# Routing one-hot construction regrouped in fp16 quads, last weight-reciprocal moved, expert output weighting pipelined one step later on the Vector engine

A Trainium2 kernel in raw Bass, reviewed for correctness before it was run.

## The reference

~~~python
import numpy as np
import jax
import jax.numpy as jnp
def _softmax(x, axis=-1):
    return jax.nn.softmax(x, axis=axis)
def _gelu(x):
    return jax.nn.gelu(x, approximate=True)
def _silu(x):
    return jax.nn.silu(x)
def _sigmoid(x):
    return jax.nn.sigmoid(x)
def _layernorm(x, axis=-1, eps=1e-05):
    m = jnp.mean(x, axis=axis, keepdims=True)
    v = jnp.var(x, axis=axis, keepdims=True)
    return (x - m) / jnp.sqrt(v + eps)
def _scatter_add(tgt, idx, src, axis=0):
    return tgt.at[idx].add(src)
def _segment_sum(src, seg, n):
    return jax.ops.segment_sum(src, seg, n)
kernel_name = 'mk_flamingo_gated_d1_seqx_r8_572e47'
def setup_inputs(seed: int=0):
    np.random.seed(seed)
    _w = jnp.asarray
    def _rec_inputs():
        import jax
        import jax.numpy as jnp
        _rk = jax.random.key(seed)
        x = 7.22e-05 + 1 * jax.random.normal(jax.random.fold_in(_rk, 1), (8, 256, 128), jnp.float32)
        _lenS = 256 - jax.random.randint(jax.random.fold_in(_rk, 7), (8,), 0, max(1, 256 // 4) + 1, jnp.int32)
        _lenS2 = 256 - jax.random.randint(jax.random.fold_in(_rk, 8), (8,), 0, max(1, 256 // 4) + 1, jnp.int32)
        _ctx_1024P = jax.random.normal(jax.random.fold_in(_rk, 11), (8, 16, 128), jnp.float32)
        _ctx_1024c = jax.random.dirichlet(jax.random.fold_in(_rk, 511), 0.3 * jnp.ones((16,), jnp.float32), (8, 256))
        _ctx_1024t = jnp.einsum('bsk,bkd->bsd', _ctx_1024c, _ctx_1024P)
        _ctx_1024t = _ctx_1024t * jax.lax.rsqrt(jnp.mean(jnp.square(_ctx_1024t)) + 1e-12) * 0.953939
        ctx_1024 = 4.13588e-05 + 0.999923 * (_ctx_1024t + 0.3 * jax.random.normal(jax.random.fold_in(_rk, 611), (8, 256, 128), jnp.float32))
        _g = jax.random.normal(jax.random.fold_in(_rk, 9001), (2, 1), jnp.float32)
        _g = jnp.sign(_g) * jnp.maximum(jnp.abs(_g), 1.0) + (_g == 0) * 1.0
        g_xattn = _g[0]
        g_ffn = _g[1]
        return (x, ctx_1024, g_xattn, g_ffn)
    x, ctx_1024, g_xattn, g_ffn = _rec_inputs()
    def _L0_xattn_setup():
        import jax, jax.numpy as jnp
        import numpy as np
        B, S, D = (4, 256, 128)
        key = jax.random.key(seed)
        ks = jax.random.split(key, 10)
        sc = 1.0 / np.sqrt(D)
        return {'x': jax.random.normal(ks[0], (B, S, D), dtype=jnp.float32), 'y': jax.random.normal(ks[1], (B, S, D), dtype=jnp.float32), 'Wq': jax.random.normal(ks[2], (D, D), dtype=jnp.float32) * sc, 'bq': jnp.zeros((D,), dtype=jnp.float32), 'Wk': jax.random.normal(ks[3], (D, D), dtype=jnp.float32) * sc, 'bk': jnp.zeros((D,), dtype=jnp.float32), 'Wv': jax.random.normal(ks[4], (D, D), dtype=jnp.float32) * sc, 'bv': jnp.zeros((D,), dtype=jnp.float32), 'Wr': jax.random.normal(ks[5], (D, D), dtype=jnp.float32) * sc, 'br': jnp.zeros((D,), dtype=jnp.float32)}
    _L0_xattn_all = _L0_xattn_setup()
    _L0_xattn_in = {k: v for k, v in _L0_xattn_all.items() if k in ('Wq', 'bq', 'Wk', 'bk', 'Wv', 'bv', 'Wr', 'br')}
    del _L0_xattn_all
    def _L0_ffn_setup():
        import jax, jax.numpy as jnp
        import numpy as np
        E = 8
        TOP_K = 2
        B, S, D = (2, 512, 128)
        H = 512
        CAPACITY = 256
        def _moe(x, Wg, W1, b1, W2, b2):
            b, s, d = x.shape
            xf = x.reshape(b * s, d)
            logits = xf.astype(jnp.float32) @ Wg.astype(jnp.float32)
            probs = jax.nn.softmax(logits, axis=-1)
            vals, idx = jax.lax.top_k(probs, TOP_K)
            w = vals / (jnp.sum(vals, axis=-1, keepdims=True) + 1e-09)
            counts = jnp.zeros((E,), dtype=jnp.int32)
            combine = jnp.zeros((b * s, E), dtype=jnp.float32)
            for k in range(TOP_K):
                oh = jax.nn.one_hot(idx[:, k], E, dtype=jnp.int32)
                pos = jnp.cumsum(oh, axis=0) - 1 + counts[None, :]
                keep = (oh == 1) & (pos < CAPACITY)
                counts = counts + jnp.sum(keep.astype(jnp.int32), axis=0)
                combine = combine + w[:, k][:, None] * keep.astype(jnp.float32)
            out = jnp.zeros_like(xf)
            for e in range(E):
                h = jax.nn.gelu(xf @ W1[e] + b1[e])
                ye = h @ W2[e] + b2[e]
                out = out + combine[:, e][:, None].astype(xf.dtype) * ye
            return out.reshape(b, s, d)
        key = jax.random.key(seed)
        k0, k1, k2, k3 = jax.random.split(key, 4)
        return {'x': jax.random.normal(k0, (B, S, D), dtype=jnp.float32), 'Wg': jax.random.normal(k1, (D, E), dtype=jnp.float32) * 0.02, 'W1': jax.random.normal(k2, (E, D, H), dtype=jnp.float32) * 0.02, 'b1': jnp.zeros((E, H), dtype=jnp.float32), 'W2': jax.random.normal(k3, (E, H, D), dtype=jnp.float32) * 0.02, 'b2': jnp.zeros((E, D), dtype=jnp.float32)}
    _L0_ffn_all = _L0_ffn_setup()
    _L0_ffn_in = {k: v for k, v in _L0_ffn_all.items() if k in ('Wg', 'W1', 'b1', 'W2', 'b2')}
    del _L0_ffn_all
    return {'x': x, 'ctx_1024': ctx_1024, 'g_xattn': g_xattn, 'g_ffn': g_ffn, 'L0_xattn_Wq': _L0_xattn_in['Wq'], 'L0_xattn_bq': _L0_xattn_in['bq'], 'L0_xattn_Wk': _L0_xattn_in['Wk'], 'L0_xattn_bk': _L0_xattn_in['bk'], 'L0_xattn_Wv': _L0_xattn_in['Wv'], 'L0_xattn_bv': _L0_xattn_in['bv'], 'L0_xattn_Wr': _L0_xattn_in['Wr'], 'L0_xattn_br': _L0_xattn_in['br'], 'L0_ffn_Wg': _L0_ffn_in['Wg'], 'L0_ffn_W1': _L0_ffn_in['W1'], 'L0_ffn_b1': _L0_ffn_in['b1'], 'L0_ffn_W2': _L0_ffn_in['W2'], 'L0_ffn_b2': _L0_ffn_in['b2']}
def reference(x, ctx_1024, g_xattn, g_ffn, L0_xattn_Wq, L0_xattn_bq, L0_xattn_Wk, L0_xattn_bk, L0_xattn_Wv, L0_xattn_bv, L0_xattn_Wr, L0_xattn_br, L0_ffn_Wg, L0_ffn_W1, L0_ffn_b1, L0_ffn_W2, L0_ffn_b2):
    import jax
    import jax.numpy as jnp
    def _L0_xattn_ref(x, y, Wq, bq, Wk, bk, Wv, bv, Wr, br):
        import jax, jax.numpy as jnp
        import numpy as np
        B, S, D = (4, 256, 128)
        Q = jnp.einsum('bsd,de->bse', x, Wq) + bq
        K = jnp.einsum('bsd,de->bse', y, Wk) + bk
        V = jnp.einsum('bsd,de->bse', y, Wv) + bv
        K_hat = jnp.cos(jnp.einsum('bsd,dr->bsr', K, Wr) + br)
        scores = jnp.einsum('bqr,bkr->bqk', Q, K_hat)
        probs = jax.nn.softmax(scores, axis=-1)
        return jnp.einsum('bqk,bkd->bqd', probs, V)
    def _L0_ffn_ref(x, Wg, W1, b1, W2, b2):
        import jax, jax.numpy as jnp
        import numpy as np
        E = 8
        TOP_K = 2
        B, S, D = (2, 512, 128)
        H = 512
        CAPACITY = 256
        def _moe(x, Wg, W1, b1, W2, b2):
            b, s, d = x.shape
            xf = x.reshape(b * s, d)
            logits = xf.astype(jnp.float32) @ Wg.astype(jnp.float32)
            probs = jax.nn.softmax(logits, axis=-1)
            vals, idx = jax.lax.top_k(probs, TOP_K)
            w = vals / (jnp.sum(vals, axis=-1, keepdims=True) + 1e-09)
            counts = jnp.zeros((E,), dtype=jnp.int32)
            combine = jnp.zeros((b * s, E), dtype=jnp.float32)
            for k in range(TOP_K):
                oh = jax.nn.one_hot(idx[:, k], E, dtype=jnp.int32)
                pos = jnp.cumsum(oh, axis=0) - 1 + counts[None, :]
                keep = (oh == 1) & (pos < CAPACITY)
                counts = counts + jnp.sum(keep.astype(jnp.int32), axis=0)
                combine = combine + w[:, k][:, None] * keep.astype(jnp.float32)
            out = jnp.zeros_like(xf)
            for e in range(E):
                h = jax.nn.gelu(xf @ W1[e] + b1[e])
                ye = h @ W2[e] + b2[e]
                out = out + combine[:, e][:, None].astype(xf.dtype) * ye
            return out.reshape(b, s, d)
        return _moe(x, Wg, W1, b1, W2, b2)
    x = x + jnp.tanh(g_xattn[0]) * _L0_xattn_ref(_layernorm(x, axis=-1), ctx_1024, L0_xattn_Wq, L0_xattn_bq, L0_xattn_Wk, L0_xattn_bk, L0_xattn_Wv, L0_xattn_bv, L0_xattn_Wr, L0_xattn_br)
    x = x + jnp.tanh(g_ffn[0]) * _L0_ffn_ref(_layernorm(x, axis=-1), L0_ffn_Wg, L0_ffn_W1, L0_ffn_b1, L0_ffn_W2, L0_ffn_b2)
    return x
_drawn_inputs = setup_inputs
def setup_inputs(seed=0):
    import zlib
    import numpy as np
    out = dict(_drawn_inputs(seed))
    spreads = {'L0_xattn_bq': (0.0, 0.1),
     'L0_xattn_bk': (0.0, 0.1),
     'L0_xattn_bv': (0.0, 0.1),
     'L0_xattn_br': (0.0, 0.1),
     'L0_ffn_b1': (0.0, 0.8),
     'L0_ffn_b2': (0.0, 0.1)}
    factors = {'L0_ffn_W1': 2.681}
    for name, (base, spread) in spreads.items():
        noise = np.random.default_rng([zlib.crc32(name.encode()), seed]).standard_normal(out[name].shape)
        drawn = base * np.exp(spread * noise) if base else spread * noise
        out[name] = jnp.asarray(drawn.astype(out[name].dtype))
    for name, factor in factors.items():
        out[name] = (out[name] * factor).astype(out[name].dtype)
    return out
~~~

## The kernel before

This version passed the check below.

Parts that the change does not touch are left out, as marked.

~~~python
from contextlib import ExitStack
import numpy as np
import concourse.bass as bass
from concourse import mybir
F32 = mybir.dt.float32
F16 = mybir.dt.float16
I32 = mybir.dt.int32
U32 = mybir.dt.uint32
ALU = mybir.AluOpType
ACT = mybir.ActivationFunctionType
AX = mybir.AxisListType
P = 128
CAPACITY = 256
TOP_K = 2
LN_EPS = 1e-5
WEIGHT_EPS = 1e-9
TWO_PI = 6.283185307179586
SIN_SCALE = 6.283185
ROUND_MAGIC = 12582912.0
def build(nc, x, ctxT, gates_in, key_pack, proj_pack, bv, W1, W2, b2, out, x2_rows):
    B, S, D = x.shape
    E, _, H = W1.shape
    N = B * S
    T = N // P
    TB = S // P
    GT = 4
    G = T // GT
    GB = GT // TB
    C = H // P
    SLOT_TILES = E * CAPACITY // P
    ST = CAPACITY // P
    ROW = D + E
    CONSTS = 10
    ROUTE_GROUPS = ((0, 3), (3, 6), (6, 7), (7, 8))
    PAD = CAPACITY
    assert D == P and TB == 2 and ST == 2 and N <= 2048
    x_rows = x.rearrange("b s d -> (b s) d")
    ctx = ExitStack()
    with ctx:
        def sb(name, shape, dt=F32):
            return ctx.enter_context(nc.sbuf_tensor(name, shape, dt))
        def sem(name):
            return ctx.enter_context(nc.semaphore(name))
        bank = [ctx.enter_context(nc.psum_tensor(f"bank{i}", [P, 512], F32)) for i in range(8)]
        ident = sb("ident", [P, P])
        tri = sb("tri", [P, P], F16)
        ones = sb("ones", [P, P], F16)
        lane_iota = sb("lane_iota", [P, P], F16)
        tile_iota = sb("tile_iota", [P, SLOT_TILES], F16)
        expert_iota = sb("expert_iota", [P, E], F16)
        token_no = sb("token_no", [P, T])
        pad_row = sb("pad_row", [P, SLOT_TILES])
        neg_half = sb("neg_half", [P, 8])
        zeros = sb("zeros", [P, 2 * ROW])
        BQ, BK, BR = E * C, E * C + 1, E * C + 2
        keys_in = sb("keys_in", [P, 2 * P + BR + 1])
        wkT, wr, bias_cols = keys_in[:, 0:P], keys_in[:, P:2 * P], keys_in[:, 2 * P:]
        projs_in = sb("projs_in", [P, 2 * P + E])
        wv, wq, wg = projs_in[:, 0:P], projs_in[:, P:2 * P], projs_in[:, 2 * P:]
        bv_all = sb("bv_all", [P, D])
        b2_all = sb("b2_all", [P, E, D])
        gates = sb("gates", [P, 2])
        tgates = sb("tgates", [P, 2])
        gated_bv = sb("gated_bv", [P, D])
        wkr = sb("wkr", [P, P])
        turn0 = sb("turn0", [P, 1])
        turn = sb("turn", [P, 1])
        w1 = sb("w1", [P, E, H])
        w2 = sb("w2", [P, E, C, D])
        x_in = sb("x_in", [P, T, D])
        yT = sb("yT", [P, N])
        stats1 = sb("stats1", [P, T, 6])
        mv1 = sb("mv1", [P, T, 2])
        rstd1 = sb("rstd1", [P, T])
        xn = sb("xn", [P, 2, GT, D])
        xnT = sb("xnT", [P, 2, GT * P])
        qT = sb("qT", [P, N])
        turns = sb("turns", [P, 2, GT * P])
        whole = sb("whole", [P, 2, GT * P])
        frac = sb("frac", [P, 2, GT * P])
        khatT = sb("khatT", [P, N])
        v = sb("v", [P, T, D])
        neg_max = sb("neg_max", [P, B, TB])
        den = sb("den", [P, B, TB])
        rden = sb("rden", [P, B, TB])
        centred = sb("centred", [P, TB, D])
        probs = sb("probs", [P, 2, TB, S])
        probsT = sb("probsT", [P, 2, TB, S])
        x1 = sb("x1", [P, T, D])
        stats2 = sb("stats2", [P, T, 6])
        mv2 = sb("mv2", [P, T, 2])
        rstd2 = sb("rstd2", [P, T])
        rows = sb("rows", [P, T, ROW])
        x2T = sb("x2T", [P, 2, TB * P])
        top = sb("top", [P, T, 8])
        top_at = sb("top_at", [P, T, 8], U32)
        top_diff = sb("top_diff", [P, T, 8])
        top_exp = sb("top_exp", [P, T, 8])
        exp_sum = sb("exp_sum", [P, T])
        w_den = sb("w_den", [P, T])
        w_top = sb("w_top", [P, T, TOP_K])
        onehot = sb("onehot", [P, T, TOP_K, E], F16)
        before = sb("before", [P, T + 1, TOP_K * E], F16)
        comb0 = sb("comb0", [P, T, E])
        comb1 = sb("comb1", [P, T, E])
        picked = sb("picked", [P, T * TOP_K, E])
        pos = sb("pos", [P, T * TOP_K])
        kept1 = sb("kept1", [P, E])
        picked1 = sb("picked1", [P, T, E])
        shift1 = sb("shift1", [P, T])
        upper = sb("upper", [P, T * TOP_K])
        over = sb("over", [P, T * TOP_K])
        lane = sb("lane", [P, T * TOP_K])
        slot_tile = sb("slot_tile", [P, T * TOP_K])
        lane_hot = sb("lane_hot", [P, T * TOP_K, P], F16)
        tile_hot = sb("tile_hot", [P, T * TOP_K, SLOT_TILES], F16)
        gather_at = sb("gather_at", [P, SLOT_TILES], I32)
        scatter_at = sb("scatter_at", [P, SLOT_TILES], I32)
        empty = sb("empty", [P, SLOT_TILES])
        empty_row = sb("empty_row", [P, SLOT_TILES])
        xe = sb("xe", [P, SLOT_TILES, ROW])
        xeT = sb("xeT", [P, 2, CAPACITY])
        hid = sb("hid", [P, 2, C, CAPACITY])
        yb = sb("yb", [P, 2, ST, D])
        ys = sb("ys", [P, 2, ST, D])
        y_loaded = [sem(f"y_loaded{g}") for g in range(G)]
        x_loaded = [sem(f"x_loaded{g}") for g in range(G)]
        keys_loaded, projs_loaded = sem("keys_loaded"), sem("projs_loaded")
        gates_loaded = sem("gates_loaded")
        bv_loaded = sem("bv_loaded")
        b2_loaded = sem("b2_loaded")
        w1_loaded = [sem(f"w1_loaded{i}") for i in range(4)]
        w2_loaded = [sem(f"w2_loaded{i}") for i in range(4)]
        pool_step = sem("pool_step")
        consts_ready = sem("consts_ready")
        zeros_ready = sem("zeros_ready")
        wkr_psum, wkr_ready, turn_psum, turn0_ready, turn_ready = (sem("wkr_psum"), sem("wkr_ready"), sem("turn_psum"),
                                                                   sem("turn0_ready"), sem("turn_ready"))
        xT_psum, xT_ready = sem("xT_psum"), sem("xT_ready")
        stats1_ready, mv1_ready, var1_ready, rstd1_ready, xn_ready = (sem("stats1_ready"), sem("mv1_ready"),
                                                                      sem("var1_ready"), sem("rstd1_ready"), sem("xn_ready"))
        z_psum, turns_ready, whole_ready, frac_ready, khat_ready = (sem("z_psum"), sem("turns_ready"), sem("whole_ready"),
                                                                    sem("frac_ready"), sem("khat_ready"))
        v_psum, v_ready, q_psum, q_ready = sem("v_psum"), sem("v_ready"), sem("q_psum"), sem("q_ready")
        tanh_ready, gated_bv_ready, xb_ready = sem("tanh_ready"), sem("gated_bv_ready"), sem("xb_ready")
        scores_psum, max_ready, probs_ready = sem("scores_psum"), sem("max_ready"), sem("probs_ready")
        probsT_psum, probsT_ready, pv_psum = sem("probsT_psum"), sem("probsT_ready"), sem("pv_psum")
        rden_ready, centred_ready, x1_ready = sem("rden_ready"), sem("centred_ready"), sem("x1_ready")
        stats2_ready, mv2_ready, var2_ready, rstd2_ready, x2_ready = (sem("stats2_ready"), sem("mv2_ready"),
# ... lines 150 to 156 left out
        x1_stored, rows_stored, pads_stored = sem("x1_stored"), sem("rows_stored"), sem("pads_stored")
        cum_psum, route_step = sem("cum_psum"), sem("route_step")
        lane_hot_ready, table_psum = sem("lane_hot_ready"), sem("table_psum")
        gather_at_ready, scatter_at_ready = sem("gather_at_ready"), sem("scatter_at_ready")
        gathered = [sem(f"gathered{e}") for e in range(E)]
# ... lines 162 to 173 left out
        logits_ps = logits_bank[:, 0:TB * E].rearrange("p (h e) -> p h e", h=TB)
        cum_ps = cum_bank[:, 0:T * TOP_K * E]
        kept_ps = cum_bank[:, T * TOP_K * E:T * TOP_K * E + E]
        table_ps = table_bank[:, 0:SLOT_TILES]
        block = ctx.enter_context(nc.Block())
        @block.sync
        def _(sp):
# ... lines 181 to 188 left out
            def load_ctx(g):
                cols = slice(g * GT * P, (g + 1) * GT * P)
                sp.dma_start(yT[:, cols], ctxT[:, cols]).then_inc(y_loaded[g], 16)
            for g in range(G):
# ... lines 193 to 196 left out
            for i in range(4):
                es = slice(i * E // 4, (i + 1) * E // 4)
                sp.dma_start(w1[:, es, :], W1[es].rearrange("e d h -> d e h")).then_inc(w1_loaded[i], 16)
                for e in range(i * E // 4, (i + 1) * E // 4):
                    sp.dma_start(w2[:, e, :, :], W2[e].rearrange("(c p) d -> p c d", p=P)).then_inc(w2_loaded[i], 16)
            sp.wait_ge(zeros_ready, 1)
            sp.dma_start(x2_rows[0:1, :], zeros[0:1, 0:ROW]).then_inc(pads_stored, 16)
            sp.dma_start(out[0:PAD, :].rearrange("(t p) d -> p t d", p=P),
                         zeros[:, 0:PAD // P * D].rearrange("p (t d) -> p t d", d=D)).then_inc(pads_stored, 16)
            for b in range(B):
                ts = slice(b * TB, (b + 1) * TB)
                sp.wait_ge(x1_ready, b + 1)
                sp.dma_start(out[PAD + b * S:PAD + (b + 1) * S, :].rearrange("(t p) d -> p t d", p=P),
                             x1[:, ts, :]).then_inc(x1_stored, 16)
                if b >= 1:
                    store_rows(b - 1)
            store_rows(B - 1)
            sp.wait_ge(x1_stored, 16 * B)
            sp.wait_ge(pads_stored, 32)
            sp.wait_ge(scattered, 16 * SLOT_TILES)
        @block.gpsimd
        def _(pool):
            pool.memset(ident[:, :], 0.0).then_inc(pool_step, 1)
            pool.memset(tri[:, :], 1.0).then_inc(pool_step, 1)
            pool.memset(ones[:, :], 1.0).then_inc(consts_ready, 1)
            pool.memset(neg_half[:, :], -0.5).then_inc(consts_ready, 1)
            pool.wait_ge(pool_step, 2)
            pool.affine_select(out=ident[:, :], in_=ident[:, :], compare_op=ALU.not_equal, fill=1.0, base=0,
                               pattern=[[-1, P]], channel_multiplier=1).then_inc(consts_ready, 1)
            pool.affine_select(out=tri[:, :], in_=tri[:, :], compare_op=ALU.is_ge, fill=0.0, base=0,
                               pattern=[[1, P]], channel_multiplier=-1).then_inc(consts_ready, 1)
            pool.memset(before[:, 0, :], 0.0).then_inc(consts_ready, 1)
            small = dict(allow_small_or_imprecise_dtypes=True)
            pool.iota(lane_iota[:, :], [[1, P]], base=1, channel_multiplier=0, **small).then_inc(consts_ready, 1)
            pool.iota(tile_iota[:, :], [[1, SLOT_TILES]], base=0, channel_multiplier=0, **small).then_inc(consts_ready, 1)
            pool.iota(expert_iota[:, :], [[1, E]], base=0, channel_multiplier=0, **small).then_inc(consts_ready, 1)
            pool.iota(token_no[:, :], [[P, T]], base=1, channel_multiplier=1, **small).then_inc(consts_ready, 1)
            pool.iota(pad_row[:, :].rearrange("p (e s) -> p e s", s=ST), [[0, E], [P, ST]], base=-(PAD - 1),
                      channel_multiplier=1, **small).then_inc(consts_ready, 1)
            pool.memset(zeros[:, :], 0.0).then_inc(zeros_ready, 1)
            def inv_std(mv, rstd, t0, n, var_sem, rstd_sem, k):
                pool.tensor_scalar(rstd[:, t0:t0 + n], mv[:, t0:t0 + n, 1], LN_EPS, None, ALU.add).then_inc(var_sem, 1)
                pool.wait_ge(var_sem, k)
                pool.tensor_tensor(rstd[:, t0:t0 + n], rstd[:, t0:t0 + n], neg_half[:, 0:n], ALU.pow).then_inc(rstd_sem, 1)
                pool.wait_ge(rstd_sem, k)
            def inv_std1(g):
                pool.wait_ge(mv1_ready, g + 1)
                inv_std(mv1, rstd1, g * GT, GT, var1_ready, rstd1_ready, g + 1)
            def fraction(g):
                if g >= 2:
                    pool.wait_ge(khat_ready, g - 1)
                pool.wait_ge(whole_ready, g + 1)
                pool.tensor_tensor(frac[:, g % 2, :], turns[:, g % 2, :], whole[:, g % 2, :],
                                   ALU.subtract).then_inc(frac_ready, 1)
            def add_bv(g):
                pool.wait_ge(xn_ready, g + 1)
                ts = slice(g * GT, (g + 1) * GT)
                pool.tensor_tensor(x_in[:, ts, :], x_in[:, ts, :],
                                   gated_bv[:, :].unsqueeze(1).broadcast_to([P, GT, D]), ALU.add).then_inc(xb_ready, 1)
            inv_std1(0)
            inv_std1(1)
            fraction(0)
            inv_std1(2)
            fraction(1)
            inv_std1(3)
            fraction(2)
            fraction(3)
            pool.wait_ge(tanh_ready, 1)
            pool.wait_ge(bv_loaded, 16)
            pool.tensor_scalar(gated_bv[:, :], bv_all[:, :], tgates[:, 0:1], None, ALU.mult).then_inc(gated_bv_ready, 1)
            pool.wait_ge(gated_bv_ready, 1)
            add_bv(0)
            def norm2(b):
                pool.wait_ge(mv2_ready, b + 1)
                inv_std(mv2, rstd2, b * TB, TB, var2_ready, rstd2_ready, b + 1)
                if b == B - 1:
                    return
                ts = slice(b * TB, (b + 1) * TB)
                if b:
                    pool.wait_ge(x2_ready, b)
                pool.tensor_tensor(centred[:, :, :], x1[:, ts, :], mv2[:, ts, 0:1].broadcast_to([P, TB, D]),
                                   ALU.subtract).then_inc(centred_ready, 1)
                pool.wait_ge(centred_ready, b + 1)
                pool.tensor_tensor(rows[:, ts, 0:D], centred[:, :, :], rstd2[:, ts].unsqueeze(2).broadcast_to([P, TB, D]),
                                   ALU.mult).then_inc(x2_ready, 1)
            def count(b):
                pool.wait_ge(onehot_ready, b + 1)
# ... lines 284 to 288 left out
            def gaps(i):
                b0, b1 = ROUTE_GROUPS[i]
                ts, n = slice(b0 * TB, b1 * TB), (b1 - b0) * TB
                pool.wait_ge(top_ready, b1)
                pool.tensor_tensor(top_diff[:, ts, :], top[:, ts, :], top[:, ts, 0:1].broadcast_to([P, n, 8]),
                                   ALU.subtract).then_inc(diff_ready, 1)
            def weights(i):
                b0, b1 = ROUTE_GROUPS[i]
                ts, n = slice(b0 * TB, b1 * TB), (b1 - b0) * TB
                k = 4 * i
                pool.wait_ge(w_rec_ready, i + 1)
                pool.tensor_tensor(w_top[:, ts, 0], w_den[:, ts], tgates[:, 1:2].broadcast_to([P, n]),
                                   ALU.mult).then_inc(weight_step, 1)
                pool.wait_ge(weight_step, k + 1)
                pool.tensor_tensor(w_top[:, ts, 1], w_top[:, ts, 0], top_exp[:, ts, 1], ALU.mult).then_inc(weight_step, 1)
                pool.tensor_tensor(comb0[:, ts, :], onehot[:, ts, 0, :], w_top[:, ts, 0:1].broadcast_to([P, n, E]),
                                   ALU.mult).then_inc(weight_step, 1)
                pool.wait_ge(weight_step, k + 3)
                pool.tensor_tensor(comb1[:, ts, :], onehot[:, ts, 1, :], w_top[:, ts, 1:2].broadcast_to([P, n, E]),
                                   ALU.mult).then_inc(weight_step, 1)
                pool.wait_ge(weight_step, k + 4)
                pool.tensor_tensor(rows[:, ts, D:ROW], comb0[:, ts, :], comb1[:, ts, :], ALU.add)\
                    .then_inc(comb_ready, b1 - b0)
            for s in range(B + 4):
                if 1 <= s <= B:
# ... lines 314 to 316 left out
                if 3 <= s < B + 3:
                    count(s - 3)
                for i, (b0, b1) in enumerate(ROUTE_GROUPS):
                    if s == b1 + 2:
                        gaps(i)
                    if s == b1 + 3:
                        weights(i)
            def gather(j):
# ... lines 325 to 327 left out
            AHEAD = 4 * ST
# ... lines 329 to 335 left out
            for e in range(E):
# ... lines 337 to 339 left out
                for j in range(e * ST, (e + 1) * ST):
                    pool.indirect_dma_start(out=out[:, :],
                                            out_offset=bass.IndirectOffsetOnAxis(ap=scatter_at[:, j:j + 1], axis=0),
                                            in_=ys[:, e % 2, j % ST, :], in_offset=None,
                                            compute_op=ALU.add).then_inc(scattered, 16)
                for j in range(e * ST + AHEAD, min((e + 1) * ST + AHEAD, SLOT_TILES)):
                    gather(j)
        @block.scalar
        def _(act):
# ... lines 349 to 392 left out
            for s in range(B + 4):
# ... lines 394 to 406 left out
                if s < B:
# ... lines 408 to 410 left out
                    for h in range(TB):
                        act.activation(probs[:, s % 2, h, :], scores_bank[s % 2][:, h * S:(h + 1) * S], ACT.Exp,
                                       bias=neg_max[:, s, h:h + 1], accum_out=den[:, s, h:h + 1]).then_inc(probs_ready, 1)
                for i, (b0, b1) in enumerate(ROUTE_GROUPS):
                    if s == b1 + 3:
                        ts = slice(b0 * TB, b1 * TB)
                        act.wait_ge(diff_ready, i + 1)
                        act.activation(top_exp[:, ts, :], top_diff[:, ts, :], ACT.Exp).then_inc(exp_ready, 1)
# ... lines 419 to 429 left out
        def _(pe):
            def turn_x(g):
                if g == 0:
                    pe.wait_ge(consts_ready, CONSTS)
                pe.wait_ge(xn_ready, g + 1)
                if g:
# ... lines 436 to 501 left out
                    b = s - 3
                    pe.wait_ge(x2_ready, b + 1)
                    if b:
                        pe.wait_ge(x2T_ready, b)
                    for h in range(TB):
                        last = pe.transpose(x2T_bank[:, h * P:(h + 1) * P], rows[:, b * TB + h, 0:D], ident[:, :])
                    last.then_inc(x2T_psum, 1)
                if 1 <= s <= B:
                    b = s - 1
                    pe.wait_ge(probsT_ready, b + 1)
                    pe.wait_ge(v_ready, b // GB + 1)
                    if b:
                        pe.wait_ge(x1_ready, b)
                    for h in range(TB):
                        for k in range(TB):
                            last = pe.matmul(pv_bank[:, h * D:(h + 1) * D], probsT[:, b % 2, k, h * P:(h + 1) * P],
                                             v[:, b * TB + k, :], start=(k == 0), stop=(k == TB - 1))
                    last.then_inc(pv_psum, 1)
                if 3 <= s:
                    b = s - 3
                    pe.wait_ge(x2T_ready, b + 1)
                    if b:
                        pe.wait_ge(top_at_ready, b)
                    for h in range(TB):
                        last = pe.matmul(logits_ps[:, h, :], x2T[:, b % 2, h * P:(h + 1) * P], wg,
                                         start=True, stop=True)
                    last.then_inc(logits_psum, 1)
            pe.wait_ge(before_ready, T)
            pe.matmul(cum_ps, tri[:, :], onehot[:, :, :, :].rearrange("p t k e -> p (t k e)"), start=True, stop=False)
            pe.matmul(cum_ps, ones[:, :], before[:, 0:T, :].rearrange("p t c -> p (t c)"), start=False, stop=True)
            pe.matmul(kept_ps, ones[:, :], before[:, T, 0:E], start=True, stop=True).then_inc(cum_psum, 1)
            for n in range(T * TOP_K):
                pe.wait_ge(lane_hot_ready, n + 1)
                last = pe.matmul(table_ps, lane_hot[:, n, :], tile_hot[:, n, :], start=(n == 0), stop=(n == T * TOP_K - 1))
            last.then_inc(table_psum, 1)
            def turn_xe(e):
                pe.wait_ge(gathered[e], 16 * ST)
                if e >= 2:
                    pe.wait_ge(xeT_ready, e - 1)
                for h in range(ST):
                    last = pe.transpose(xeT_bank[e % 2][:, h * P:(h + 1) * P], xe[:, e * ST + h, 0:D], ident[:, :])
                last.then_inc(xeT_psum, 1)
            def up(e):
                if e % 2 == 0:
                    pe.wait_ge(w1_loaded[e // 2], 16)
                pe.wait_ge(xeT_ready, e + 1)
                for c in range(C):
                    if e >= 2 and c % 2 == 0:
                        pe.wait_ge(hid_ready, (e - 2) * (C // 2) + c // 2 + 1)
                    last = pe.matmul(up_bank[e % 2][c // 2][:, c % 2 * CAPACITY:(c % 2 + 1) * CAPACITY],
                                     w1[:, e, c * P:(c + 1) * P], xeT[:, e % 2, :], start=True, stop=True)
                    if c % 2:
                        last.then_inc(up_psum, 1)
            def down(e):
                if e % 2 == 0:
                    pe.wait_ge(w2_loaded[e // 2], 32)
                pe.wait_ge(hid_ready, (e + 1) * (C // 2))
                if e >= 2:
                    pe.wait_ge(yb_ready, e - 1)
                else:
                    pe.wait_ge(scatter_at_ready, 1)
                for h in range(ST):
                    for c in range(C):
                        last = pe.matmul(down_bank[e % 2][:, h * D:(h + 1) * D], hid[:, e % 2, c, h * P:(h + 1) * P],
                                         w2[:, e, c, :], start=(c == 0), stop=(c == C - 1))
                last.then_inc(down_psum, 1)
            turn_xe(0)
# ... lines 569 to 576 left out
        def _(dve):
# ... lines 578 to 588 left out
            def normalise(g):
# ... lines 590 to 592 left out
                for i in range(GT):
                    t = g * GT + i
                    last = dve.tensor_scalar(xn[:, g % 2, i, :], x_in[:, t, :], mv1[:, t, 0:1], rstd1[:, t:t + 1],
                                             ALU.subtract, ALU.mult)
                last.then_inc(xn_ready, 1)
            def round_turns(g):
# ... lines 599 to 607 left out
            dve.wait_ge(wkr_psum, 1)
            dve.tensor_scalar(wkr[:, :], xT_bank[:, 0:P], 1.0 / TWO_PI, None, ALU.mult).then_inc(wkr_ready, 1)
            dve.wait_ge(turn_psum, 1)
            dve.tensor_scalar(turn0[:, :], q_bank[:, 0:1], bias_cols[:, BR:BR + 1], None, ALU.add).then_inc(turn0_ready, 1)
            dve.wait_ge(turn0_ready, 1)
            dve.tensor_scalar(turn[:, :], turn0[:, :], 1.0 / TWO_PI, 0.25, ALU.mult, ALU.add).then_inc(turn_ready, 1)
            stats_x(0)
            stats_x(1)
# ... lines 616 to 633 left out
            def residual(b):
# ... lines 635 to 637 left out
                for h in range(TB):
                    t = b * TB + h
                    last = dve.scalar_tensor_tensor(out=x1[:, t, :], in0=pv_bank[:, h * D:(h + 1) * D],
                                                    scalar=rden[:, b, h:h + 1], in1=x_in[:, t, :],
                                                    op0=ALU.mult, op1=ALU.add)
                last.then_inc(x1_ready, 1)
            def route_top(b):
# ... lines 645 to 653 left out
            def route_onehot(b):
                ts = slice(b * TB, (b + 1) * TB)
                dve.wait_ge(top_at_ready, b + 1)
                dve.tensor_tensor(onehot[:, ts, :, :],
                                  expert_iota[:, :].unsqueeze(1).unsqueeze(1).broadcast_to([P, TB, TOP_K, E]),
                                  top_at[:, ts, 0:TOP_K].unsqueeze(3).broadcast_to([P, TB, TOP_K, E]),
                                  ALU.is_equal).then_inc(onehot_ready, 1)
            def weight_recip(i):
                b0, b1 = ROUTE_GROUPS[i]
                ts = slice(b0 * TB, b1 * TB)
                dve.wait_ge(exp_ready, i + 1)
                dve.tensor_reduce(exp_sum[:, ts], top_exp[:, ts, :], AX.X, ALU.add).then_inc(exp_sum_ready, 1)
                dve.wait_ge(exp_sum_ready, i + 1)
                dve.scalar_tensor_tensor(out=w_den[:, ts], in0=exp_sum[:, ts], scalar=WEIGHT_EPS, in1=top_exp[:, ts, 1],
                                         op0=ALU.mult, op1=ALU.add).then_inc(w_den_ready, 1)
                dve.wait_ge(w_den_ready, 2 * i + 1)
                dve.tensor_scalar(w_den[:, ts], w_den[:, ts], 1.0, None, ALU.add).then_inc(w_den_ready, 1)
                dve.wait_ge(w_den_ready, 2 * i + 2)
                dve.reciprocal(w_den[:, ts], w_den[:, ts]).then_inc(w_rec_ready, 1)
            dve.wait_ge(consts_ready, CONSTS)
            for s in range(B + 4):
                if 1 <= s <= B:
                    dve.wait_ge(probs_ready, TB * s)
                    dve.reciprocal(rden[:, s - 1, :], den[:, s - 1, :]).then_inc(rden_ready, 1)
                if s < B:
                    scores_max(s)
                if 1 <= s <= B:
                    b = s - 1
                    residual(b)
                if 3 <= s < B + 3:
                    route_top(s - 3)
                if 1 <= s <= B:
                    dve.wait_ge(x1_ready, b + 1)
                    for t in range(b * TB, (b + 1) * TB):
                        last = dve.bn_stats(stats2[:, t, :], x1[:, t, :])
                    last.then_inc(stats2_ready, 1)
                if 3 <= s < B + 3:
                    route_at(s - 3)
                if 1 <= s <= B:
                    dve.wait_ge(stats2_ready, b + 1)
                    for t in range(b * TB, (b + 1) * TB):
                        last = dve.bn_aggr(mv2[:, t, :], stats2[:, t, :])
                    last.then_inc(mv2_ready, 1)
                if 3 <= s < B + 3:
                    route_onehot(s - 3)
                if s == B:
                    dve.wait_ge(rstd2_ready, B)
                    for t in range(b * TB, (b + 1) * TB):
                        last = dve.tensor_scalar(rows[:, t, 0:D], x1[:, t, :], mv2[:, t, 0:1], rstd2[:, t:t + 1],
                                                 ALU.subtract, ALU.mult)
                    last.then_inc(x2_ready, 1)
                for i, (b0, b1) in enumerate(ROUTE_GROUPS):
                    if s == b1 + 3:
                        weight_recip(i)
            step = 0
            def chain(last):
                nonlocal step
                step += 1
                last.then_inc(route_step, 1)
                return step
            pairs = lambda a: a[:, :].rearrange("p (t k) -> p t k", k=TOP_K)
            dve.wait_ge(cum_psum, 1)
            dve.wait_ge(onehot_ready, B)
            n_picked = chain(dve.tensor_tensor(picked[:, :, :], onehot[:, :, :, :].rearrange("p t k e -> p (t k) e"),
                                               cum_ps.rearrange("p (n e) -> p n e", e=E), ALU.mult))
            n_kept = chain(dve.tensor_scalar(kept1[:, :], kept_ps, float(CAPACITY), None, ALU.min))
            dve.wait_ge(route_step, n_picked)
            n_pos = chain(dve.tensor_reduce(pos[:, :], picked[:, :, :], AX.X, ALU.add))
            dve.wait_ge(route_step, n_kept)
            n_picked1 = chain(dve.tensor_tensor(picked1[:, :, :], onehot[:, :, 1, :],
                                                kept1[:, :].unsqueeze(1).broadcast_to([P, T, E]), ALU.mult))
            dve.wait_ge(route_step, n_picked1)
            n_shift = chain(dve.tensor_reduce(shift1[:, :], picked1[:, :, :], AX.X, ALU.add))
            dve.wait_ge(route_step, n_shift)
            n_pos = chain(dve.tensor_tensor(pairs(pos)[:, :, 1], pairs(pos)[:, :, 1], shift1[:, :], ALU.add))
            dve.wait_ge(route_step, n_pos)
            n_upper = chain(dve.tensor_scalar(upper[:, :], pos[:, :], float(P), None, ALU.is_gt))
            n_over = chain(dve.tensor_scalar(over[:, :], pos[:, :], float(CAPACITY), float(SLOT_TILES), ALU.is_gt, ALU.mult))
            dve.wait_ge(route_step, n_upper)
            n_lane = chain(dve.scalar_tensor_tensor(out=lane[:, :], in0=upper[:, :], scalar=-float(P), in1=pos[:, :],
                                                    op0=ALU.mult, op1=ALU.add))
            dve.wait_ge(route_step, n_over)
            n_up = chain(dve.tensor_tensor(upper[:, :], upper[:, :], over[:, :], ALU.add))
            dve.wait_ge(route_step, n_up)
            n_tile = chain(dve.scalar_tensor_tensor(out=pairs(slot_tile), in0=top_at[:, :, 0:TOP_K], scalar=float(ST),
                                                    in1=pairs(upper), op0=ALU.mult, op1=ALU.add))
            dve.wait_ge(route_step, n_tile)
            chain(dve.tensor_tensor(tile_hot[:, :, :],
                                    tile_iota[:, :].unsqueeze(1).broadcast_to([P, T * TOP_K, SLOT_TILES]),
                                    slot_tile[:, :].unsqueeze(2).broadcast_to([P, T * TOP_K, SLOT_TILES]), ALU.is_equal))
            for n in range(T * TOP_K):
                dve.tensor_scalar(lane_hot[:, n, :], lane_iota[:, :], lane[:, n:n + 1],
                                  token_no[:, n // TOP_K:n // TOP_K + 1], ALU.is_equal, ALU.mult).then_inc(lane_hot_ready, 1)
            dve.wait_ge(table_psum, 1)
            dve.tensor_copy(gather_at[:, :], table_ps).then_inc(gather_at_ready, 1)
            n_empty = chain(dve.tensor_scalar(empty[:, :], table_ps, 0.0, None, ALU.is_equal))
            dve.wait_ge(route_step, n_empty)
            n_row = chain(dve.tensor_tensor(empty_row[:, :], empty[:, :], pad_row[:, :], ALU.mult))
            dve.wait_ge(route_step, n_row)
            dve.scalar_tensor_tensor(out=scatter_at[:, :], in0=table_ps, scalar=float(PAD - 1), in1=empty_row[:, :],
                                     op0=ALU.add, op1=ALU.add).then_inc(scatter_at_ready, 1)
            def copy_xeT(e):
                dve.wait_ge(xeT_psum, e + 1)
                if e >= 2:
                    dve.wait_ge(up_psum, (e - 1) * (C // 2))
                dve.tensor_copy(xeT[:, e % 2, :], xeT_bank[e % 2][:, 0:CAPACITY]).then_inc(xeT_ready, 1)
            copy_xeT(0)
            for e in range(E):
                if e + 1 < E:
                    copy_xeT(e + 1)
                dve.wait_ge(down_psum, e + 1)
                if e == 0:
                    dve.wait_ge(b2_loaded, 16)
                dve.tensor_tensor(yb[:, e % 2, :, :], down_bank[e % 2][:, 0:ST * D].rearrange("p (s d) -> p s d", s=ST),
                                  b2_all[:, e, :].unsqueeze(1).broadcast_to([P, ST, D]), ALU.add).then_inc(yb_ready, 1)
                dve.wait_ge(yb_ready, e + 1)
                if e >= 2:
                    dve.wait_ge(scattered, 16 * ST * (e - 1))
                for h in range(ST):
                    last = dve.tensor_scalar(ys[:, e % 2, h, :], yb[:, e % 2, h, :], xe[:, e * ST + h, D + e:D + e + 1],
                                             None, ALU.mult)
                last.then_inc(ys_ready, 1)
def _lay_out(inputs):
    col = lambda name: inputs["L0_xattn_" + name][:, None]
    x, ctx = inputs["x"], inputs["ctx_1024"]
    W1, b1 = inputs["L0_ffn_W1"], inputs["L0_ffn_b1"]
    return {
        "x": x,
        "ctxT": ctx.reshape(-1, ctx.shape[-1]).T,
        "gates": np.concatenate([inputs["g_xattn"], inputs["g_ffn"]]),
        "keys": np.concatenate([inputs["L0_xattn_Wk"].T, inputs["L0_xattn_Wr"], b1.reshape(-1, x.shape[-1]).T,
                                col("bq"), col("bk"), col("br")], axis=1),
        "projs": np.concatenate([inputs["L0_xattn_Wv"], inputs["L0_xattn_Wq"], inputs["L0_ffn_Wg"]], axis=1),
        "bv": inputs["L0_xattn_bv"],
        "W1": W1,
        "W2": inputs["L0_ffn_W2"],
        "b2": inputs["L0_ffn_b2"],
    }
def kernel(**inputs):
    import concourse.bacc as _bacc
    from concourse.bass_utils import run_bass_kernel_spmd as _run
    nc = _bacc.Bacc("TRN2", target_bir_lowering=False, num_devices=1)
    inputs = {name: np.asarray(a) for name, a in inputs.items()}
    arrays, args = {}, []
    for name, a in _lay_out(inputs).items():
        a = np.ascontiguousarray(a)
        arrays[f"in_{name}"] = a
        args.append(nc.dram_tensor(f"in_{name}", a.shape, mybir.dt.from_np(a.dtype), kind="ExternalInput").ap())
    B, S, D = inputs["x"].shape
    E = inputs["L0_ffn_W1"].shape[0]
    out = nc.dram_tensor("out", (CAPACITY + B * S, D), F32, kind="ExternalOutput").ap()
    x2_rows = nc.dram_tensor("x2_rows", (1 + B * S, D + E), F32, kind="Internal").ap()
    build(nc, *args, out, x2_rows)
    r = _run(nc, [arrays], core_ids=[0])
    return r.results[0]["out"][CAPACITY:].reshape(B, S, D)
~~~

## The change

The slot table that maps expert slots to tokens is built with fewer, wider Vector instructions: lanes, slot tiles and token numbers become fp16 like the iotas, with four token-choice pairs innermost, so 32 `tensor_scalar` calls become four `tensor_tensor` calls. The token number moves from the lane one-hot to the tile one-hot through a new buffer, `token_hot`. The last group's weight reciprocal is placed inside the routing chain, so the Vector engine does not wait on the Exp before starting it. In the expert loop, the copy of the transposed rows for expert e+2 is issued ahead of the weighting of expert e.

~~~diff
--- before.py
+++ after.py
@@ -29,8 +29,10 @@
     C = H // P
     SLOT_TILES = E * CAPACITY // P
     ST = CAPACITY // P
     ROW = D + E
+    QUAD = 4
+    QUADS = T * TOP_K // QUAD
     CONSTS = 10
     ROUTE_GROUPS = ((0, 3), (3, 6), (6, 7), (7, 8))
     PAD = CAPACITY
     assert D == P and TB == 2 and ST == 2 and N <= 2048
@@ -44,12 +46,12 @@
         bank = [ctx.enter_context(nc.psum_tensor(f"bank{i}", [P, 512], F32)) for i in range(8)]
         ident = sb("ident", [P, P])
         tri = sb("tri", [P, P], F16)
         ones = sb("ones", [P, P], F16)
-        lane_iota = sb("lane_iota", [P, P], F16)
-        tile_iota = sb("tile_iota", [P, SLOT_TILES], F16)
+        lane_iota = sb("lane_iota", [P, P, QUAD], F16)
+        tile_iota = sb("tile_iota", [P, SLOT_TILES, QUAD], F16)
         expert_iota = sb("expert_iota", [P, E], F16)
-        token_no = sb("token_no", [P, T])
+        token_no = sb("token_no", [P, T, TOP_K], F16)
         pad_row = sb("pad_row", [P, SLOT_TILES])
         neg_half = sb("neg_half", [P, 8])
         zeros = sb("zeros", [P, 2 * ROW])
         BQ, BK, BR = E * C, E * C + 1, E * C + 2
@@ -109,12 +111,13 @@
         picked1 = sb("picked1", [P, T, E])
         shift1 = sb("shift1", [P, T])
         upper = sb("upper", [P, T * TOP_K])
         over = sb("over", [P, T * TOP_K])
-        lane = sb("lane", [P, T * TOP_K])
-        slot_tile = sb("slot_tile", [P, T * TOP_K])
-        lane_hot = sb("lane_hot", [P, T * TOP_K, P], F16)
-        tile_hot = sb("tile_hot", [P, T * TOP_K, SLOT_TILES], F16)
+        lane = sb("lane", [P, T * TOP_K], F16)
+        slot_tile = sb("slot_tile", [P, T * TOP_K], F16)
+        lane_hot = sb("lane_hot", [P, QUADS, P, QUAD], F16)
+        tile_hot = sb("tile_hot", [P, QUADS, SLOT_TILES, QUAD], F16)
+        token_hot = sb("token_hot", [P, QUADS, SLOT_TILES, QUAD], F16)
         gather_at = sb("gather_at", [P, SLOT_TILES], I32)
         scatter_at = sb("scatter_at", [P, SLOT_TILES], I32)
         empty = sb("empty", [P, SLOT_TILES])
         empty_row = sb("empty_row", [P, SLOT_TILES])
@@ -226,12 +229,12 @@
             pool.affine_select(out=tri[:, :], in_=tri[:, :], compare_op=ALU.is_ge, fill=0.0, base=0,
                                pattern=[[1, P]], channel_multiplier=-1).then_inc(consts_ready, 1)
             pool.memset(before[:, 0, :], 0.0).then_inc(consts_ready, 1)
             small = dict(allow_small_or_imprecise_dtypes=True)
-            pool.iota(lane_iota[:, :], [[1, P]], base=1, channel_multiplier=0, **small).then_inc(consts_ready, 1)
-            pool.iota(tile_iota[:, :], [[1, SLOT_TILES]], base=0, channel_multiplier=0, **small).then_inc(consts_ready, 1)
+            pool.iota(lane_iota[:, :, :], [[1, P], [0, QUAD]], base=1, channel_multiplier=0, **small).then_inc(consts_ready, 1)
+            pool.iota(tile_iota[:, :, :], [[1, SLOT_TILES], [0, QUAD]], base=0, channel_multiplier=0, **small).then_inc(consts_ready, 1)
             pool.iota(expert_iota[:, :], [[1, E]], base=0, channel_multiplier=0, **small).then_inc(consts_ready, 1)
-            pool.iota(token_no[:, :], [[P, T]], base=1, channel_multiplier=1, **small).then_inc(consts_ready, 1)
+            pool.iota(token_no[:, :, :], [[P, T], [0, TOP_K]], base=1, channel_multiplier=1, **small).then_inc(consts_ready, 1)
             pool.iota(pad_row[:, :].rearrange("p (e s) -> p e s", s=ST), [[0, E], [P, ST]], base=-(PAD - 1),
                       channel_multiplier=1, **small).then_inc(consts_ready, 1)
             pool.memset(zeros[:, :], 0.0).then_inc(zeros_ready, 1)
             def inv_std(mv, rstd, t0, n, var_sem, rstd_sem, k):
@@ -531,9 +534,9 @@
             pe.matmul(cum_ps, ones[:, :], before[:, 0:T, :].rearrange("p t c -> p (t c)"), start=False, stop=True)
             pe.matmul(kept_ps, ones[:, :], before[:, T, 0:E], start=True, stop=True).then_inc(cum_psum, 1)
             for n in range(T * TOP_K):
                 pe.wait_ge(lane_hot_ready, n + 1)
-                last = pe.matmul(table_ps, lane_hot[:, n, :], tile_hot[:, n, :], start=(n == 0), stop=(n == T * TOP_K - 1))
+                last = pe.matmul(table_ps, lane_hot[:, n // QUAD, :, n % QUAD], token_hot[:, n // QUAD, :, n % QUAD], start=(n == 0), stop=(n == T * TOP_K - 1))
             last.then_inc(table_psum, 1)
             def turn_xe(e):
                 pe.wait_ge(gathered[e], 16 * ST)
                 if e >= 2:
@@ -701,9 +704,9 @@
                     for t in range(b * TB, (b + 1) * TB):
                         last = dve.tensor_scalar(rows[:, t, 0:D], x1[:, t, :], mv2[:, t, 0:1], rstd2[:, t:t + 1],
                                                  ALU.subtract, ALU.mult)
                     last.then_inc(x2_ready, 1)
-                for i, (b0, b1) in enumerate(ROUTE_GROUPS):
+                for i, (b0, b1) in enumerate(ROUTE_GROUPS[:-1]):
                     if s == b1 + 3:
                         weight_recip(i)
             step = 0
             def chain(last):
@@ -718,8 +721,9 @@
                                                cum_ps.rearrange("p (n e) -> p n e", e=E), ALU.mult))
             n_kept = chain(dve.tensor_scalar(kept1[:, :], kept_ps, float(CAPACITY), None, ALU.min))
             dve.wait_ge(route_step, n_picked)
             n_pos = chain(dve.tensor_reduce(pos[:, :], picked[:, :, :], AX.X, ALU.add))
+            weight_recip(len(ROUTE_GROUPS) - 1)
             dve.wait_ge(route_step, n_kept)
             n_picked1 = chain(dve.tensor_tensor(picked1[:, :, :], onehot[:, :, 1, :],
                                                 kept1[:, :].unsqueeze(1).broadcast_to([P, T, E]), ALU.mult))
             dve.wait_ge(route_step, n_picked1)
@@ -737,14 +741,20 @@
             dve.wait_ge(route_step, n_up)
             n_tile = chain(dve.scalar_tensor_tensor(out=pairs(slot_tile), in0=top_at[:, :, 0:TOP_K], scalar=float(ST),
                                                     in1=pairs(upper), op0=ALU.mult, op1=ALU.add))
             dve.wait_ge(route_step, n_tile)
-            chain(dve.tensor_tensor(tile_hot[:, :, :],
-                                    tile_iota[:, :].unsqueeze(1).broadcast_to([P, T * TOP_K, SLOT_TILES]),
-                                    slot_tile[:, :].unsqueeze(2).broadcast_to([P, T * TOP_K, SLOT_TILES]), ALU.is_equal))
-            for n in range(T * TOP_K):
-                dve.tensor_scalar(lane_hot[:, n, :], lane_iota[:, :], lane[:, n:n + 1],
-                                  token_no[:, n // TOP_K:n // TOP_K + 1], ALU.is_equal, ALU.mult).then_inc(lane_hot_ready, 1)
+            quads = lambda a, m: (a[:, :].rearrange("p (g q) -> p g q", q=QUAD).unsqueeze(2)
+                                  .broadcast_to([P, QUADS, m, QUAD]))
+            n_hot = chain(dve.tensor_tensor(tile_hot[:, :, :, :],
+                                            tile_iota[:, :, :].unsqueeze(1).broadcast_to([P, QUADS, SLOT_TILES, QUAD]),
+                                            quads(slot_tile, SLOT_TILES), ALU.is_equal))
+            dve.wait_ge(route_step, n_hot)
+            chain(dve.tensor_tensor(token_hot[:, :, :, :], tile_hot[:, :, :, :],
+                                    quads(token_no[:, :, :].rearrange("p t k -> p (t k)"), SLOT_TILES), ALU.mult))
+            for g in range(0, QUADS, 2):
+                gs = slice(g, g + 2)
+                dve.tensor_tensor(lane_hot[:, gs, :, :], lane_iota[:, :, :].unsqueeze(1).broadcast_to([P, 2, P, QUAD]),
+                                  quads(lane, P)[:, gs, :, :], ALU.is_equal).then_inc(lane_hot_ready, 2 * QUAD)
             dve.wait_ge(table_psum, 1)
             dve.tensor_copy(gather_at[:, :], table_ps).then_inc(gather_at_ready, 1)
             n_empty = chain(dve.tensor_scalar(empty[:, :], table_ps, 0.0, None, ALU.is_equal))
             dve.wait_ge(route_step, n_empty)
@@ -756,12 +766,9 @@
                 dve.wait_ge(xeT_psum, e + 1)
                 if e >= 2:
                     dve.wait_ge(up_psum, (e - 1) * (C // 2))
                 dve.tensor_copy(xeT[:, e % 2, :], xeT_bank[e % 2][:, 0:CAPACITY]).then_inc(xeT_ready, 1)
-            copy_xeT(0)
-            for e in range(E):
-                if e + 1 < E:
-                    copy_xeT(e + 1)
+            def weigh(e):
                 dve.wait_ge(down_psum, e + 1)
                 if e == 0:
                     dve.wait_ge(b2_loaded, 16)
                 dve.tensor_tensor(yb[:, e % 2, :, :], down_bank[e % 2][:, 0:ST * D].rearrange("p (s d) -> p s d", s=ST),
@@ -772,8 +779,14 @@
                 for h in range(ST):
                     last = dve.tensor_scalar(ys[:, e % 2, h, :], yb[:, e % 2, h, :], xe[:, e * ST + h, D + e:D + e + 1],
                                              None, ALU.mult)
                 last.then_inc(ys_ready, 1)
+            copy_xeT(0)
+            for e in range(E + 1):
+                if e + 1 < E:
+                    copy_xeT(e + 1)
+                if e:
+                    weigh(e - 1)
 def _lay_out(inputs):
     col = lambda name: inputs["L0_xattn_" + name][:, None]
     x, ctx = inputs["x"], inputs["ctx_1024"]
     W1, b1 = inputs["L0_ffn_W1"], inputs["L0_ffn_b1"]
~~~

## The check

The check is the build for the chip, then a run in the instruction-level simulator with its race detector on. The run must end, and the outputs must be finite and agree with the reference within bounds. The ways it can end:

A. it passes
B. a data race: two accesses to the same memory (SBUF, PSUM or DRAM) that nothing orders, a PSUM bank conflict among them
C. a semaphore race: a wait that different increments can meet, or an increment or clear that is not ordered with a wait and can change what the wait sees
D. deadlock or hang: instructions wait on each other for ever, whether the build finds the cycle, the simulator stops, or the run times out
E. NaN or inf turns up in an output or on the way
F. wrong values: finite, but they differ from the reference by more than the check allows
G. a read of memory that was never written or still holds another tile's data, or an access out of bounds
H. the build refuses the kernel: no space, an operand or instruction that the hardware rules do not allow, or a check of the builder such as low-precision accumulation
I. the chip stops the program with an error

## The review, before the run

**Sizes.** T=16, TOP_K=2, QUAD=4, QUADS=8, SLOT_TILES=16, E=8, ST=2, C=4.

**fp16 values.** `token_no` runs from 1 to 128·15+127+1 = 2048. Every integer up to 2048 is exact in fp16, and `N <= 2048` is asserted. `lane` is `pos` or `pos-128`. For kept pairs it is 1..128, and for overflowing pairs it exceeds 128 and matches no lane. `slot_tile` is at most 14+1+16 = 31, and anything from 16 up matches no tile. Each slot receives one product 1·token in fp32 PSUM, so the table is unchanged.

**Layout.** Pair n = t·2+k sits at quad n//4, position n%4. `lane`, `slot_tile` and the flattened `token_no` are all split by `"p (g q) -> p g q"`, and PE reads `[:, n // QUAD, :, n % QUAD]`, so the indices agree. The strided operands step 4 elements along the partition, with dim 0 still the partition. The new tensor_tensor patterns have three free dims, as `route_onehot` already had with unmergeable strides. The iotas keep ten `consts_ready` increments.

**`lane_hot_ready`.** There are four instructions of +8, total 32. PE waits for n+1, so the first increment releases n=0..7, exactly quads 0 and 1, and the rest follow likewise. Increments above one already occur (`comb_ready, b1 - b0`). All eight quads are written and none is rewritten.

**`token_hot`.** DVE writes it before `lane_hot`. PE is ordered only by the later DVE increment, as it was for `tile_hot` in the version that passed. The read of `tile_hot` waits on `n_hot`. `lane` was written before `n_tile`, which was waited on.

**`weight_recip(3)`.** It now follows `wait_ge(cum_psum, 1)`, so PE must reach the cum matmuls without it.
- They need `before_ready >= T`, which Pool's `count(7)` completes at s=10. That precedes `weights(3)` at s=11, the only consumer of the fourth `w_rec_ready`.
- `weights(2)` at s=10 still gets its reciprocal inside the loop.
- `exp_ready` 4 comes from ACT after Pool's `gaps(3)` at s=10.
- Its own waits (exp_sum 4, w_den 7 and 8) keep their order, and it does not touch `route_step`. No cycle.

**Expert loop, the place deserving the least trust.** DVE order is now copy0, copy1, copy2, weigh0, copy3, weigh1, …, copy7, weigh5, weigh6, weigh7, so all eight weighings run.
- copy(k) needs turn(k) and `up_psum >= 2(k-1)`, which is up(k-2).
- turn(k) needs `xeT_ready >= k-1` and `gathered[k]`. For k≥4 the gather follows scatter(k-4), hence weigh(k-4). DVE has already done weigh(k-3) by then.
- If PE places turn(k) after down(k-1), that needs `yb_ready >= k-2`, again weigh(k-3), already done.
- Of PE's steps for expert k, only down(k) needs weigh(k-2), which follows copy(k), and down(k) must follow turn(k) anyway. The PE call order is among the omitted lines, but no order that worked before closes a cycle.

**Buffer reuse.**
- `xeT[k%2]` is guarded by the `up_psum` wait.
- `xeT_bank` is guarded by `xeT_ready`.
- `down_bank` is guarded by `yb_ready`, or by `scatter_at_ready` for e<2.
- `ys` is guarded by `scattered`, with the same thresholds as before.
- Within `xeT_bank` and within `down_bank`, simultaneous PE and DVE work lands in opposite-parity banks.

**Space.** The added buffers cost about 1.9 KB per partition on roughly 170 KB, inside the usable SBUF that the Trainium skill's "SBUF — State Buffer" page gives (about 208 KiB).

**Builder checks.** The fp16 outputs are elementwise and both reductions still write fp32. Slicing a broadcast access pattern, `quads(lane, P)[:, gs, :, :]`, and an iota with an innermost step of 0 are the newest forms. Both are ordinary patterns.

Chances: A 92%, B 2%, C 1%, D 2%, E 0.3%, F 1%, G 0.4%, H 1%, I 0.3%.

Forecast: A

## The result

The version passed the check.

## Which parts matter

Each of these was run through the same check:

- the change without its part at lines 230 to 535 (from `pool.iota(lane_iota[:, :], [[1, P]], base=1, channel_multiplier=0, **s`) of the kernel before: was refused by the build ("AssertionError: matmul output partition dimension mismatch: expected 512 (lhsT free dimension), but got 128 /   line 819, in kernel: build(nc, *args, out, x2_rows) /   line 432, in build: @block.tensor")
- the change without its part at lines 722 to 746 (from `dve.wait_ge(route_step, n_kept)`) of the kernel before: was refused by the build ("ValueError: Cannot broadcast to fewer dimensions /   line 812, in kernel: build(nc, *args, out, x2_rows) /   line 579, in build: @block.vector")

## Why

The version ended, matched the reference and raised no race. Each place below holds for a reason that can be read largely from the printed code; the rest of Pool's `count`, the lines ahead of Pool's scatters, the first gathers and the PE call order are in omitted lines and are inferred.

**Table product.** The token number moves from the left factor to the right one. Each matmul now multiplies a 0/1 `lane_hot` by `token_hot`, so every kept pair still adds one token number to its slot. Token numbers run from 1 to 128·15 + 127 + 1 = 2048. fp16 holds all of these exactly, and `N <= 2048` guards the limit. The old `lane_hot` was already F16 and carried the token number, so the limit is not new. A larger N without the assert would round odd numbers above 2048 and gather wrong rows (not run).

**Overflowing pairs.** Their `slot_tile` is at least 16, so they match no value of `tile_iota`. Fp16 rounding of a large `lane` does no harm.

**Quad indexing.** Writers split n = 2t + k by `"p (g q) -> p g q"`. PE reads `[:, n // QUAD, :, n % QUAD]`, which is the same split.

**`lane_hot_ready`.** Four instructions add `2 * QUAD` = 8 each, 32 in all, and PE waits for n + 1 up to 32. The first +8 releases n = 0..7, which are quads 0 and 1, exactly what that instruction wrote. An increment larger than the pairs written would have let PE read unwritten `lane_hot` (not run).

**`token_hot`.** PE has no wait of its own on it. For the check it is covered because DVE issues it before the first `lane_hot` instruction, whose increment PE does wait for. Its read of `tile_hot` on DVE is covered by `dve.wait_ge(route_step, n_hot)`.

**`weight_recip(3)`.** On DVE it now stands after `dve.wait_ge(cum_psum, 1)`. PE's cumulative matmuls stand after `pe.wait_ge(before_ready, T)`. Pool reaches its last `count` at s = 10 and waits for the fourth reciprocal only in `weights(3)` at s = 11. The holder therefore comes earlier in Pool's order than the waiter, and no cycle closes. `weights(2)` at s = 10 is served by `weight_recip(2)`, which stays in the DVE loop. In Pool's code order the wait in `weights(2)` stands ahead of `gaps(3)`, and ACT's fourth Exp waits for `gaps(3)`. On DVE `weight_recip(2)` must therefore stay ahead of `weight_recip(3)`; the reverse order would deadlock (not run).

**Expert loop.** DVE order becomes copy0, copy1, copy2, weigh0, copy3, weigh1, and so on to weigh7.
- `copy_xeT(k)` overwrites `xeT[k % 2]` only after `up_psum` reaches 2(k−1), which means up(0) to up(k−2) are done.
- `AHEAD = 4 * ST` gathers four experts ahead. For k ≥ 4 the gather for expert k follows the scatter of expert k−4, and DVE has already issued weigh(k−3) when it reaches copy(k).
- With `AHEAD = 2 * ST`, copy2 would stand before weigh0 in DVE order. The gather it needs would come only after the scatter of expert 0, which needs weigh0: a deadlock (not run).

**What the partial runs show.** Both stopped in the build. Without the iota and matmul part, the old `lane_hot[:, n, :]` spans 128·4 elements of the new buffer: "expected 512 (lhsT free dimension), but got 128". Without the one-hot part, which by its line range also holds the inserted `weight_recip` call, the old three-dimensional broadcast meets the new three-dimensional `tile_iota` after `unsqueeze(1)`: "Cannot broadcast to fewer dimensions". They show that declaration, producer and consumer must change together.

**Not settled.** Neither partial run reached the simulator, so none isolates the semaphore counts, the moved reciprocal or the new expert order. The PE call order in the expert loop is in omitted lines. Only the pass speaks for it.

## On a chip

No chip run is shown, so the timing gain is not shown either. PE learns that `token_hot` is written only through the increment of a later DVE instruction. The Trainium skill's "VectorE: DVE Perf Modes" page calls the drain between DVE instructions no data-visibility fence and reports stale same-engine reads without a semaphore; it does not measure this cross-engine form.

## The review in hindsight

The forecast was right. The deciding step was listing the new DVE order in full ("copy0, copy1, copy2, weigh0, copy3, weigh1") and setting each copy against the weighing its gather depends on. That gave weigh(k-4) needed against weigh(k-3) already issued. The same method settled the moved reciprocal: Pool's `count(7)` at s=10 was placed before `weights(3)` at s=11.

The fp16 step was sound, though it missed a shorter argument: the old `lane_hot` was already F16 and already held the token number.

The PE order in the expert loop could not be read. The review said so and argued from the waits inside `turn_xe` and `down`, which is reasoning and not a trace. The pass agrees with it but does not test it separately.

## What to carry to other kernels

When one instruction replaces several and increments by more than one, check that each increment releases exactly the items that instruction wrote, and that the total equals the last wait. When work is moved later on one engine, list that engine's new order and place every consumer's wait in its own engine's order before judging whether a cycle closes. When a buffer gains a dimension, change the declaration, producer and consumer together: both partial versions here were refused by the build over shapes.
